# A change to a kernel

A Trainium2 kernel in raw Bass. Each change is traced through the code before it is run; then its result is given, and at the end why.

## The inputs

The reference program's inputs, by name, type and shape:

~~~text
L0_attn_a_inputs_q: float32 [8, 512, 256]
L0_attn_a_Wq: float32 [256, 256]
L0_attn_a_bq: float32 [256]
L0_attn_a_Wk: float32 [256, 256]
L0_attn_a_bk: float32 [256]
L0_attn_a_Wv: float32 [256, 256]
L0_attn_a_bv: float32 [256]
L0_attn_a_Wo: float32 [256, 256]
L0_attn_a_bo: float32 [256]
L0_attn_b_in_proj_w: float32 [1024, 256]
L0_attn_b_conv_w: float32 [512, 512, 4]
L0_attn_b_conv_b: float32 [512]
L0_attn_b_dt_w: float32 [512, 512]
L0_attn_b_dt_b: float32 [512]
L0_attn_b_A_log: float32 [512, 16]
L0_attn_b_D: float32 [512]
L0_attn_b_B_w: float32 [16, 512]
L0_attn_b_C_w: float32 [16, 512]
L0_attn_b_out_w: float32 [256, 512]
L0_ffn_Wr: float32 [256, 8]
L0_ffn_br: float32 [8]
L0_ffn_W1: float32 [8, 256, 512]
L0_ffn_b1: float32 [8, 512]
L0_ffn_W2: float32 [8, 512, 256]
L0_ffn_b2: float32 [8, 256]
~~~

## The kernel

This version passes the check below. Parts that the changes do not touch are left out, as marked.

~~~python
from contextlib import ExitStack
import concourse.bass as bass
from concourse import mybir
P = 128
BATCH, SEQ, D = 8, 512, 256
TOK = BATCH * SEQ
NCH = TOK // P
CPB = SEQ // P
KD = D // P
HEAD = 16
E, HID = 8, 512
KH = HID // P
DI, NS, TAPS = 512, 16, 4
KI = DI // P
TILES = NCH + E - 1
PAD = TAPS - 1
LN_EPS, NORM_EPS = 1e-5, 1e-6
F32 = mybir.dt.float32
F32R = mybir.dt.float32r
I32 = mybir.dt.int32
U32 = mybir.dt.uint32
ALU = mybir.AluOpType
ACT = mybir.ActivationFunctionType
AX = mybir.AxisListType
ds = bass.DynSlice
CONV_AT = (2, 3, 4, 5, 11, 12, 13, 15)
OUT_AT = (7, 8)
DT_AT = (17, 19, 21, 23)
BC_AT = 24
Z_AT = (25, 27, 28, 29)
U_AT = (2, 3, 7, 8)
TH_AT = (9, 10, 11, 12)
ZTH_AT = (13, 14, 15, 15)
POOL_C = (1, 3, 5, 7, 9, 11, 13, 15)
NPC, NVC = len(POOL_C), NS - len(POOL_C)
def pool_c(st):
    return sum(s < st for s in POOL_C)
C_ID, C_TRI, C_ONE, C_BLK = 0, P, 2 * P, 3 * P
C_RST = 4 * P
C_THR = C_RST + E * NCH
C_DESC = C_THR + NCH
C_IOTA = C_DESC + E
C_STK = C_IOTA + 40
C_ALL = C_STK + 32
def build(nc, T):
    with ExitStack() as ctx:
        sems = {}
        def S(name):
            if name not in sems:
                sems[name] = ctx.enter_context(nc.semaphore(name))
            return sems[name]
        def sb(name, shape, dt=F32):
            return ctx.enter_context(nc.sbuf_tensor(name, shape, dt))
        x = sb("x", [P, NCH, D])
        cst = sb("cst", [P, C_ALL])
        stats = sb("stats", [P, NCH, 6])
        mean, rstd = sb("mean", [P, NCH]), sb("rstd", [P, NCH])
        nw = [sb(f"nw{i}", [P, NCH]) for i in range(4)]
        ident = cst[:, C_ID:C_ID + P]
        tri, ones = cst[:, C_TRI:C_TRI + P], cst[:, C_ONE:C_ONE + P]
        blk = cst[:, C_BLK:C_BLK + P]
        tapw = sb("tapw", [P, TAPS, KD, DI])
        zw = sb("zw", [P, KD, DI])
        dtw = sb("dtw", [P, KI, DI])
        bcw = sb("bcw", [P, KI, 2 * NS])
# ... lines 66 to 78 left out
        AR = 34000
        arena = sb("arena", [P, AR])
        class Space:
            def __init__(self, at):
                self.at = at
            def take(self, n):
                v = arena[:, self.at:self.at + n]
                self.at += n
                assert self.at <= AR, self.at
                return v
# ... lines 89 to 92 left out
        FEED = fs.at
# ... lines 94 to 97 left out
        bo = s.take(D)
        bq = s.take(KD)
        a_xn = s.take(CPB * D).rearrange("p (c d) -> p c d", c=CPB)
        a_xt = s.take(KD * SEQ).rearrange("p (k t) -> p k t", k=KD)
        a_eq = s.take(KD * SEQ).rearrange("p (k t) -> p k t", k=KD)
        a_rq = s.take(KD * SEQ).rearrange("p (k t) -> p k t", k=KD)
        a_qf = s.take(KD * SEQ).rearrange("p (k t) -> p k t", k=KD)
        a_k = s.take(CPB * D).rearrange("p (c d) -> p c d", c=CPB)
        a_ek = s.take(CPB * D).rearrange("p (c d) -> p c d", c=CPB)
        a_v = s.take(CPB * KD * (P + 1)).rearrange("p (c k n) -> p c k n", c=CPB, k=KD)
        a_kv = s.take(KD * P).rearrange("p (k n) -> p k n", k=KD)
        a_z = s.take(KD * P).rearrange("p (k n) -> p k n", k=KD)
        a_nr = s.take(KD * SEQ).rearrange("p (k t) -> p k t", k=KD)
        a_o = s.take(KD * SEQ).rearrange("p (k t) -> p k t", k=KD)
        a_y = s.take(CPB * D).rearrange("p (c d) -> p c d", c=CPB)
        s = Space(FEED)
        f_xn = s.take(NCH * D).rearrange("p (c d) -> p c d", c=NCH)
        f_gather = f_xn
# ... lines 116 to 144 left out
        ps = [ctx.enter_context(nc.psum_tensor(f"ps{i}", [P, 512], F32)) for i in range(8)]
        xs = nc.dram_tensor("sorted_rows", (TILES * P, D), F32, kind="Internal").ap()
        ys = [nc.dram_tensor(f"sorted_results{r}", (TILES * P, D), F32, kind="Internal").ap() for r in range(2)]
        block = ctx.enter_context(nc.Block())
        def row(c):
            return ds(c, 1) if not isinstance(c, int) else slice(c, c + 1)
        def load_ffn(eng, r):
            for e in range(E):
                eng.dma_start(w1[:, e], T["W1"][e].rearrange("(k p) h -> p k h", p=P)).then_inc(S(f"ld_ffn{r}"), 16)
                eng.dma_start(w2[:, e], T["W2"][e].rearrange("(k p) d -> p k d", p=P)).then_inc(S(f"ld_ffn{r}"), 16)
            eng.dma_start(b2, T["b2"].partition_broadcast(P)).then_inc(S(f"ld_ffn{r}"), 16)
        LD_FFN = 16 * (2 * E + 1)
        @block.sync
        def _(sp):
            xin = T["x"].rearrange("b (c p) d -> p b c d", p=P)
            sp.dma_start(cst[:, :], T["cst"]).then_inc(S("ld_cst"), 16)
            for b in range(BATCH):
                sp.dma_start(x[:, b * CPB:(b + 1) * CPB, :], xin[:, b]).then_inc(S(f"ld_x{min(b, 1)}"), 16)
            sp.wait_ge(S("ld_x1"), 16 * (BATCH - 1))
            load_ffn(sp, 0)
            sp.wait_ge(S("a_xupd"), BATCH)
            sp.dma_start(ipw, T["ip_x"].rearrange("(k p) d -> p k d", p=P)).then_inc(S("ld_ipw"), 16)
            for k in range(TAPS):
                if k:
                    sp.wait_ge(S("tap_mm"), KD * k)
                sp.dma_start(cw, T["conv"][k].rearrange("(k p) d -> p k d", p=P)).then_inc(S(f"ld_cw{k}"), 16)
            def tiles_loop(r):
                def at(j):
                    return xs[j * P:(j + 1) * P] if isinstance(j, int) else xs[ds(j * P, P)]
                def load(j, par):
                    sp.dma_start(t_x[par], at(j)).then_inc(S(f"f{r}_x{par}"), 16)
                H = TILES // 2
                sp.wait_ge(S(f"f{r}_scat"), 16 * NCH)
                load(0, 0)
                load(1, 1)
                def turn(i, more):
                    sp.wait_ge(S(f"f{r}_tr0"), i + 1)
                    load(2 * i + 2, 0)
                    if more:
                        sp.wait_ge(S(f"f{r}_tr1"), i + 1)
                        load(2 * i + 3, 1)
                turn(0, True)
                with sp.Fori(1, H - 1) as i:
                    turn(i, True)
                turn(H - 1, False)
            tiles_loop(0)
            sp.wait_ge(S("m_xupd"), 2 * BATCH)
            load_ffn(sp, 1)
            tiles_loop(1)
            out = T["out"].rearrange("b (c p) d -> p b c d", p=P)
            for b in range(BATCH):
                sp.wait_ge(S("f1_xupd"), b + 1)
                sp.dma_start(out[:, b], x[:, b * CPB:(b + 1) * CPB, :]).then_inc(S("out_done"), 16)
            sp.wait_ge(S("out_done"), 16 * BATCH)
        @block.gpsimd
        def _(g):
            g.memset(a_y, 0.0).then_inc(S("zero"), 1)
            g.wait_ge(S("zero"), 1)
            z = a_y.rearrange("p c d -> p (c d)")[:, 0:D]
            g.dma_start(xs.rearrange("(n p) d -> p n d", p=P), z.unsqueeze(1).to_broadcast([P, TILES, D]))\
                .then_inc(S("xs_zeroed"), 16)
            g.memset(a_v[:, :, :, P:P + 1], 1.0).then_inc(S("a_vone"), 1)
            def scatter(r):
                g.wait_ge(S(f"f{r}_pos"), 1)
                if r == 0:
                    g.wait_ge(S("xs_zeroed"), 16)
                for c in range(NCH):
                    g.indirect_dma_start(out=xs, out_offset=bass.IndirectOffsetOnAxis(ap=pos[:, c:c + 1], axis=0),
                                         in_=f_xn[:, c, :], in_offset=None).then_inc(S(f"f{r}_scat"), 16)
            def store_tiles(r):
                def store(j, par, n):
                    g.wait_ge(S(f"f{r}_y{par}"), n)
                    g.dma_start(ys[r][j * P:(j + 1) * P] if isinstance(j, int) else ys[r][ds(j * P, P)],
                                t_y[par]).then_inc(S(f"f{r}_st{par}"), 16)
                H = TILES // 2
                store(0, 0, 1)
                store(1, 1, 1)
                with g.Fori(1, H) as i:
                    store(2 * i, 0, i + 1)
                    store(2 * i + 1, 1, i + 1)
                store(TILES - 1, 0, H + 1)
            def gather(r):
                g.wait_ge(S(f"f{r}_st0"), 16 * (TILES - TILES // 2))
                g.wait_ge(S(f"f{r}_st1"), 16 * (TILES // 2))
                for c in range(NCH):
                    g.indirect_dma_start(out=f_gather[:, c, :], out_offset=None, in_=ys[r],
                                         in_offset=bass.IndirectOffsetOnAxis(ap=pos[:, c:c + 1], axis=0))\
                        .then_inc(S(f"f_g{c // CPB}"), 16)
            scatter(0)
            store_tiles(0)
            gather(0)
            g.wait_ge(S("f0_xupd"), BATCH)
            for a in m_a:
                g.memset(a[:, :, 0:1], 0.0).then_inc(S("m_zero"), 1)
            g.memset(m_xt[:, :, 0:PAD], 0.0).then_inc(S("m_zero"), 1)
            def pairs(b):
                for p in range(NS // 2):
                    n = 2 * p
                    for st in (n, n + 1):
                        if st in POOL_C:
                            g.wait_ge(S("m_scan"), NS * b + st + 1)
                            g.wait_ge(S("m_cs"), NPC * b + pool_c(st) + 1)
                            g.tensor_tensor(m_b[st % 4], m_b[st % 4], m_c.unsqueeze(1).to_broadcast([P, KI, SEQ]),
                                            ALU.mult).then_inc(S("m_cp"), 1)
                    g.wait_ge(S("m_c"), NVC * b + n + 2 - pool_c(n + 2))
                    g.wait_ge(S("m_cp"), NPC * b + pool_c(n + 2))
                    g.wait_ge(S("m_nsum"), (NS // 2) * b + p)
                    g.tensor_tensor(m_q, m_b[n % 4], m_b[(n + 1) % 4], ALU.add).then_inc(S("m_q"), 1)
            pairs(0)
            with g.Fori(1, BATCH) as b:
                pairs(b)
            scatter(1)
            store_tiles(1)
            gather(1)
        @block.scalar
        def _(a):
            a.dma_start(wqkv[:, :, 0:D], T["Wq"].rearrange("(k p) n -> p k n", p=P)).then_inc(S("ld_a"), 16)
            a.dma_start(wqkv[:, :, D:2 * D], T["Wk"].rearrange("(k p) n -> p k n", p=P)).then_inc(S("ld_a"), 16)
            a.dma_start(wqkv[:, :, 2 * D:3 * D], T["Wv"].rearrange("(k p) n -> p k n", p=P)).then_inc(S("ld_a"), 16)
            a.dma_start(wo, T["Wo"].rearrange("(k p) n -> p k n", p=P)).then_inc(S("ld_a"), 16)
            a.dma_start(bkv, T["bkv"].partition_broadcast(P)).then_inc(S("ld_a"), 16)
            a.dma_start(bo, T["bo"].partition_broadcast(P)).then_inc(S("ld_a"), 16)
            a.dma_start(bq, T["bq"]).then_inc(S("ld_a"), 16)
            a.dma_start(wr[:, :, :], T["Wr"].rearrange("(k p) e -> p k e", p=P)).then_inc(S("ld_r"), 16)
            a.dma_start(br[:, :], T["br"].partition_broadcast(P)).then_inc(S("ld_r"), 16)
            a.dma_start(b1t[:, :, :], T["b1"]).then_inc(S("ld_r"), 16)
            a.wait_ge(S("ld_x1"), 16 * (BATCH - 1))
            for dst, name in ((zw, "zw"), (dtw, "dtw"), (bcw, "bcw"), (outw, "outw")):
                a.dma_start(dst[:, :, :], T[name].rearrange("(k p) n -> p k n", p=P)).then_inc(S("ld_m"), 16)
            a.dma_start(a_neg[:, :, :], T["A_log"]).then_inc(S("ld_m"), 16)
            a.dma_start(mvec[:, :, :], T["mvec"]).then_inc(S("ld_m"), 16)
            def xt_copy(b):
                a.wait_ge(S("a_tr"), b + 1)
                a.wait_ge(S("a_kvp"), CPB * b)
                for k in range(KD):
                    last = a.activation(a_xt[:, k, :], ps[k][:, :], ACT.Copy)
                last.then_inc(S("a_xt"), 1)
            def attention(b, more):
                a.wait_ge(S("a_q"), b + 1)
                a.wait_ge(S("a_qf"), b)
                for k in range(KD):
                    last = a.activation(a_eq[:, k, :], ps[2 + k][:, :], ACT.Exp, bias=bq[:, k:k + 1])
                last.then_inc(S("a_eq"), 1)
                a.wait_ge(S("a_kb"), CPB * b + CPB)
                a.wait_ge(S("a_kf"), b)
                a.activation(a_ek, a_k, ACT.Exp).then_inc(S("a_ek"), 1)
                if more:
                    xt_copy(b + 1)
            a.wait_ge(S("ld_a"), 16 * 7)
            xt_copy(0)
            attention(0, True)
            with a.Fori(1, BATCH - 1) as b:
                attention(b, True)
            attention(BATCH - 1, False)
            def feed(r):
                for b in range(BATCH):
                    a.wait_ge(S(f"f{r}_tr"), b + 1)
                    if b >= 2:
                        a.wait_ge(S(f"f{r}_lgmm"), b - 1)
                    for k in range(KD):
                        last = a.activation(f_xt[b % 2][:, k, :], ps[2 * (b % 2) + k][:, :], ACT.Copy)
                    last.then_inc(S(f"f{r}_xt"), 1)
                a.wait_ge(S(f"f{r}_lg"), 1)
                a.activation(r_ex, r_lg, ACT.Exp).then_inc(S(f"f{r}_ex"), 1)
                if r == 0:
                    for k in range(TAPS):
                        for d in range(KD):
                            n = KD * k + d
                            a.wait_ge(S("tap_mm"), n + 1)
                            a.activation(tapw[:, k, d, :], ps[n % 2][:, :], ACT.Copy).then_inc(S("tapw"), 1)
                    a.wait_ge(S("ld_m"), 16 * 6)
                    a.activation(a_neg[:, :, :], a_neg[:, :, :], ACT.Exp).then_inc(S("m_aexp"), 1)
                    a.wait_ge(S("m_aexp"), 1)
                    a.activation(a_neg[:, :, :], a_neg[:, :, :], ACT.Copy, scale=-1.0).then_inc(S("m_aexp"), 1)
                    a.activation(mvec[:, 1, :], mvec[:, 1, :], ACT.Copy, scale=0.5).then_inc(S("m_aexp"), 1)
                def xt(par, n):
                    a.wait_ge(S(f"f{r}_tr{par}"), n + 1)
                    a.wait_ge(S(f"f{r}_h{par}"), n)
                    a.activation(t_xt[par], ps[par][:, 0:KD * P].rearrange("p (k t) -> p k t", k=KD), ACT.Copy)\
                        .then_inc(S(f"f{r}_xt{par}"), 1)
                def relu(e, par, n):
                    a.wait_ge(S(f"f{r}_ht{par}"), n + 1)
                    a.wait_ge(S(f"f{r}_ymm{par}"), n)
                    for k in range(KH):
                        last = a.activation(t_ht[par][:, k, :], ps[4 + par][:, k * P:(k + 1) * P], ACT.Relu,
                                            bias=b1t[:, row(e), k:k + 1].rearrange("p a b -> p (a b)"))
                    last.then_inc(S(f"f{r}_relu{par}"), 1)
                def expert(j):
                    return a.value_load(tile_e[0:1, ds(j, 1)] if not isinstance(j, int) else tile_e[0:1, j:j + 1],
                                        min_val=0, max_val=E - 1)
                H = TILES // 2
                a.wait_ge(S(f"f{r}_pos"), 1)
                xt(0, 0)
                xt(1, 0)
                def turn(i, more):
                    relu(expert(2 * i), 0, i)
                    xt(0, i + 1)
                    relu(expert(2 * i + 1), 1, i)
                    if more:
                        xt(1, i + 1)
                turn(0, True)
                with a.Fori(1, H - 1) as i:
                    turn(i, True)
                turn(H - 1, False)
                relu(expert(TILES - 1), 0, H)
# ... lines 350 to 362 left out
            def m_thevac(n, par, o):
                a.wait_ge(S("m_dmm"), KI * n + o + 1)
                a.activation(m_dt[par][:, o, :], ps[o % 2][:, :], ACT.Tanh, bias=mvec[:, 1, o:o + 1], scale=0.5)\
                    .then_inc(S("m_th"), 1)
            def m_bchi(n, par):
                a.wait_ge(S("m_bcmm"), n + 1)
                a.activation(m_bc[par][0:2 * NS, :], ps[0][0:2 * NS, :], ACT.Copy).then_inc(S("m_bchi"), 1)
            def m_zevac(n, par, o):
                a.wait_ge(S("m_zmm"), KI * n + o + 1)
                a.activation(m_sz[par][:, o, :], ps[(o + 1) % 2][:, :], ACT.Tanh, scale=0.5).then_inc(S("m_zth"), 1)
            def m_pre(n, par, st):
# ... lines 374 to 381 left out
                if st in ZTH_AT:
                    for o in range(KI):
                        if ZTH_AT[o] == st:
                            m_zevac(n, par, o)
            def m_scan(b, par, more):
                for st in range(NS):
                    n = NS * b + st
# ... lines 389 to 396 left out
                    a.wait_ge(S("m_db"), n + 1)
                    a.activation(m_b[st % 4], m_b[st % 4], ACT.Copy, bias=1e-6).then_inc(S("m_eps"), 1)
                    if st in POOL_C:
                        a.wait_ge(S("m_cb"), n + 1)
                        a.wait_ge(S("m_cp"), NPC * b + pool_c(st))
                        a.activation(m_c, ps[3][:, :], ACT.Copy).then_inc(S("m_cs"), 1)
                    if more:
                        m_pre(b + 1, 1 - par, st)
# ... lines 405 to 416 left out
        def _(v):
            chain = S("v_chain")
            count = [0]
            def link(ins):
                count[0] += 1
                ins.then_inc(chain, 1)
                v.wait_ge(chain, count[0])
            def row_stats(c):
                return v.bn_stats(out=stats[:, row(c), :].rearrange("p a s -> p (a s)"),
                                  in_=x[:, row(c), :].rearrange("p a d -> p (a d)"))
            def layer_norm_scales(r):
                me, m2e, mo, m2o = stats[:, :, 1], stats[:, :, 2], stats[:, :, 4], stats[:, :, 5]
                d, q, var, t = [w[:, :] for w in nw]
                v.tensor_tensor(d, me, mo, ALU.subtract)
                v.tensor_tensor(q, me, mo, ALU.add)
                link(v.tensor_tensor(t, m2e, m2o, ALU.add))
                v.tensor_scalar(mean[:, :], q, 0.5, None, ALU.mult)
                link(v.tensor_scalar(var, t, 1.0 / D, LN_EPS, ALU.mult, ALU.add))
                link(v.tensor_tensor(q, d, d, ALU.mult))
                link(v.scalar_tensor_tensor(out=d, in0=q, scalar=0.25, in1=var, op0=ALU.mult, op1=ALU.add))
                y = rstd[:, :]
                link(v.tensor_scalar(y.bitcast(I32), d.bitcast(I32), -0.5, 1597463007.0, ALU.mult, ALU.add))
                for _ in range(4):
                    link(v.tensor_tensor(q, y, y, ALU.mult))
                    link(v.scalar_tensor_tensor(out=t, in0=q, scalar=-0.5, in1=d, op0=ALU.mult, op1=ALU.mult))
                    link(v.scalar_tensor_tensor(out=y, in0=t, scalar=1.5, in1=y, op0=ALU.add, op1=ALU.mult))
            def ln_apply(out, c):
                return v.tensor_scalar(out, x[:, row(c), :].rearrange("p a d -> p (a d)"), mean[:, row(c)],
                                       rstd[:, row(c)], ALU.subtract, ALU.mult)
            v.wait_ge(S("ld_cst"), 16)
            for c in range(NCH):
                if c == 0:
                    v.wait_ge(S("ld_x0"), 16)
                if c == CPB:
                    v.wait_ge(S("ld_x1"), 16 * (BATCH - 1))
                last = row_stats(c)
            link(last)
            layer_norm_scales("a")
            def a_norm(b):
                v.wait_ge(S("a_tr"), b)
                for c in range(CPB):
                    last = ln_apply(a_xn[:, c, :], CPB * b + c)
                last.then_inc(S("a_xn"), 1)
            def a_project(b, more):
                v.wait_ge(S("a_eq"), b + 1)
                for k in range(KD):
                    last = v.tensor_scalar(a_rq[:, k, :], ps[2 + k][:, :], bq[:, k:k + 1], 0.0, ALU.add, ALU.max)
                last.then_inc(S("a_rq"), 1)
                if more:
                    a_norm(b + 1)
                if not (isinstance(b, int) and b == 0):
                    v.wait_ge(S("a_kvmm"), b)
                for c in range(CPB):
                    v.wait_ge(S("a_kvp"), CPB * b + c + 1)
                    v.tensor_tensor(a_v[:, c, :, 0:P], ps[4 + c % 2][:, D:2 * D].rearrange("p (k n) -> p k n", k=KD),
                                    bkv[:, D:2 * D].rearrange("p (k n) -> p k n", k=KD), ALU.add)
                    v.tensor_tensor(a_k[:, c, :], ps[4 + c % 2][:, 0:D], bkv[:, 0:D], ALU.add).then_inc(S("a_kb"), 1)
                v.wait_ge(S("a_ek"), b + 1)
                v.tensor_scalar(a_ek, a_ek, 1.0, None, ALU.min).then_inc(S("a_ekmin"), 1)
                v.wait_ge(S("a_ekmin"), b + 1)
                v.scalar_tensor_tensor(out=a_k, in0=a_k, scalar=0.0, in1=a_ek, op0=ALU.max, op1=ALU.add)\
                    .then_inc(S("a_kf"), 1)
            def a_normalise(b):
                v.wait_ge(S("a_on"), b + 1)
                for k in range(KD):
                    last = v.tensor_scalar(a_nr[:, k, :], ps[4 + k][:, :], NORM_EPS, None, ALU.max)
                last.then_inc(S("a_nmax"), 1)
                v.wait_ge(S("a_nmax"), b + 1)
                v.reciprocal(a_nr, a_nr).then_inc(S("a_nrec"), 1)
                v.wait_ge(S("a_nrec"), b + 1)
                for k in range(KD):
                    last = v.tensor_tensor(a_o[:, k, :], ps[2 + k][:, :], a_nr[:, k, :], ALU.mult)
                last.then_inc(S("a_o"), 1)
            def a_qfeature(b):
                v.wait_ge(S("a_eq"), b + 1)
                v.wait_ge(S("a_on"), b)
                v.scalar_tensor_tensor(out=a_qf, in0=a_eq, scalar=1.0, in1=a_rq, op0=ALU.min, op1=ALU.add)\
                    .then_inc(S("a_qf"), 1)
            def a_mask(b):
                v.wait_ge(S("a_kvmm"), b + 1)
                for k in range(KD):
                    g = ps[0][:, k * (P + 1):(k + 1) * (P + 1)]
                    v.tensor_tensor(a_kv[:, k, :], g[:, 0:P], blk, ALU.mult)
                    last = v.tensor_scalar(a_z[:, k, :], blk, g[:, P:P + 1], None, ALU.mult)
                last.then_inc(S("a_mask"), 1)
            def a_update(b):
                v.wait_ge(S("a_ymm"), b + 1)
                for h in range(2):
                    last = v.tensor_tensor(a_y[:, 2 * h:2 * h + 2, :],
                                           ps[6 + h][:, :].rearrange("p (c d) -> p c d", c=2),
                                           bo.unsqueeze(1).to_broadcast([P, 2, D]), ALU.add)
                last.then_inc(S("a_yb"), 1)
                v.wait_ge(S("a_yb"), b + 1)
                xv = x[:, ds(CPB * b, CPB) if not isinstance(b, int) else slice(CPB * b, CPB * b + CPB), :]
                v.tensor_tensor(xv, xv, a_y, ALU.add).then_inc(S("a_xadd"), 1)
                v.wait_ge(S("a_xadd"), b + 1)
                for c in range(CPB):
                    last = row_stats(CPB * b + c)
                last.then_inc(S("a_xupd"), 1)
            def attention(b, before, more):
                a_project(b, more)
                if before:
                    a_normalise(b - 1)
                a_qfeature(b)
                a_mask(b)
                if before:
                    a_update(b - 1)
            v.wait_ge(S("ld_a"), 16 * 7)
            v.wait_ge(S("a_vone"), 1)
            v.wait_ge(S("xs_zeroed"), 16)
            a_norm(0)
            attention(0, False, True)
            with v.Fori(1, BATCH - 1) as b:
                attention(b, True, True)
            attention(BATCH - 1, True, False)
            a_normalise(BATCH - 1)
            a_update(BATCH - 1)
            def feed(r, updated, n_updated):
                v.wait_ge(S(updated), n_updated)
                layer_norm_scales(f"f{r}")
                for c in range(NCH):
                    last = ln_apply(f_xn[:, c, :], c)
                    if c % CPB == CPB - 1:
# ... lines 540 to 580 left out
                link(v.tensor_reduce(r_te40, c2, AX.X, ALU.add))
                v.tensor_scalar(tile_e[:, :], r_te40, float(E - 1), None, ALU.min).then_inc(S(f"f{r}_pos"), 1)
                def hid(par, n):
                    v.wait_ge(S(f"f{r}_h{par}"), n + 1)
                    v.wait_ge(S(f"f{r}_ht{par}"), n)
                    v.tensor_copy(t_h[par], ps[2 + par][:, :]).then_inc(S(f"f{r}_hc{par}"), 1)
# ... lines 587 to 593 left out
                H = TILES // 2
# ... lines 595 to 617 left out
            v.wait_ge(S("f0_xupd"), BATCH)
            v.wait_ge(S("m_zero"), 3)
            v.tensor_copy(stack[:, :], cst[0:4 * NS, C_STK:C_STK + 2 * NS]).then_inc(S("m_stack"), 1)
            layer_norm_scales("m")
            v.wait_ge(S("m_aexp"), 3)
            link(v.tensor_scalar(far[:, :], a_neg[:, :, :].rearrange("p k s -> p (k s)"), -5.0, None, ALU.is_lt))
            v.tensor_reduce(far_sum[:, :], far[:, :], AX.X, ALU.add).then_inc(S("m_far"), 1)
            v.wait_ge(S("m_farsum"), 1)
            link(v.tensor_copy(far_flag[:, :], ps[7][:, 0:1]))
            def m_norm(n):
                v.wait_ge(S("m_tr"), n)
                for c in range(CPB):
                    last = ln_apply(m_xn[:, c, :], CPB * n + c)
                last.then_inc(S("m_xn"), 1)
            def m_dtw(n, par):
                v.wait_ge(S("m_th"), KI * n + KI)
                v.tensor_scalar(m_dt[par], m_dt[par], 1.0, 0.5, ALU.add, ALU.mult).then_inc(S("m_dt0"), 1)
                v.wait_ge(S("m_dt0"), n + 1)
                v.tensor_scalar(m_dt[par], m_dt[par], 1e-4, 1.0, ALU.max, ALU.min).then_inc(S("m_dt1"), 1)
                v.wait_ge(S("m_dt1"), n + 1)
                v.tensor_tensor(m_w, m_dt[par], m_u[par], ALU.mult).then_inc(S("m_w"), 1)
            def m_bclo(n, par):
                v.wait_ge(S("m_bchi"), n + 1)
                v.tensor_tensor(m_bc[par][2 * NS:4 * NS, :], ps[0][0:2 * NS, :], m_bc[par][0:2 * NS, :].bitcast(F32),
                                ALU.subtract).then_inc(S("m_bclo"), 1)
            def m_gate(n, par, o):
                v.wait_ge(S("m_zth"), KI * n + o + 1)
                v.scalar_tensor_tensor(out=m_sz[par][:, o, :], in0=m_sz[par][:, o, :], scalar=1.0,
                                       in1=ps[(o + 1) % 2][:, :], op0=ALU.add, op1=ALU.mult).then_inc(S("m_sz"), 1)
            def m_final(b, par):
                v.wait_ge(S("m_nsum"), (NS // 2) * (b + 1))
# ... lines 649 to 737 left out
        def _(t):
            def turned(bank, src, k, n):
                return t.transpose(bank, src[:, k * P:(k + 1) * P], ident)
            def a_turn(b):
                t.wait_ge(S("a_xn"), b + 1)
                t.wait_ge(S("a_xt"), b)
                t.wait_ge(S("a_mask"), b)
                for k in range(KD):
                    for c in range(CPB):
                        last = turned(ps[k][:, c * P:(c + 1) * P], a_xn[:, c, :], k, c)
                last.then_inc(S("a_tr"), 1)
            def a_project(b):
                t.wait_ge(S("a_xt"), b + 1)
                if not (isinstance(b, int) and b == 0):
                    t.wait_ge(S("a_qf"), b)
                for m in range(KD):
                    for k in range(KD):
                        last = t.matmul(ps[2 + m][:, :], wqkv[:, k, m * P:(m + 1) * P], a_xt[:, k, :],
                                        start=(k == 0), stop=(k == KD - 1))
                last.then_inc(S("a_q"), 1)
                for c in range(CPB):
                    t.wait_ge(S("a_kb"), CPB * b + max(c - 1, 0))
                    for k in range(KD):
                        last = t.matmul(ps[4 + c % 2][:, :], a_xt[:, k, c * P:(c + 1) * P], wqkv[:, k, D:3 * D],
                                        start=(k == 0), stop=(k == KD - 1))
                    last.then_inc(S("a_kvp"), 1)
            def a_attend(b):
                t.wait_ge(S("a_qf"), b + 1)
                t.wait_ge(S("a_mask"), b + 1)
                for k in range(KD):
                    t.matmul(ps[2 + k][:, :], a_kv[:, k, :], a_qf[:, k, :], start=True, stop=True)
                    last = t.matmul(ps[4 + k][:, :], a_z[:, k, :], a_qf[:, k, :], start=True, stop=True)
                last.then_inc(S("a_on"), 1)
            def a_kvmm(b):
                t.wait_ge(S("a_kf"), b + 1)
                for k in range(KD):
                    for c in range(CPB):
                        last = t.matmul(ps[0][:, k * (P + 1):(k + 1) * (P + 1)], a_k[:, c, k * P:(k + 1) * P],
                                        a_v[:, c, k, :], start=(c == 0), stop=(c == CPB - 1))
                last.then_inc(S("a_kvmm"), 1)
            def a_out(b):
                t.wait_ge(S("a_o"), b + 1)
                for c in range(CPB):
                    for k in range(KD):
                        last = t.matmul(ps[6 + c // 2][:, (c % 2) * D:(c % 2) * D + D], a_o[:, k, c * P:(c + 1) * P],
                                        wo[:, k, :], start=(k == 0), stop=(k == KD - 1))
                last.then_inc(S("a_ymm"), 1)
            def attention(b, before, more):
                a_project(b)
                if before:
                    t.wait_ge(S("a_rq"), b + 1)
                    t.wait_ge(S("a_eq"), b + 1)
                    t.wait_ge(S("a_kb"), CPB * b + CPB)
                    a_attend(b - 1)
                a_kvmm(b)
                if before:
                    a_out(b - 1)
                if more:
                    a_turn(b + 1)
            t.wait_ge(S("ld_cst"), 16)
            t.wait_ge(S("ld_a"), 16 * 7)
            t.wait_ge(S("a_vone"), 1)
            a_turn(0)
            attention(0, False, True)
            with t.Fori(1, BATCH - 1) as b:
                attention(b, True, True)
            attention(BATCH - 1, True, False)
            a_attend(BATCH - 1)
            a_out(BATCH - 1)
            def feed(r):
                t.wait_ge(S("ld_r"), 16 * 3)
                if r == 0:
# ... lines 810 to 845 left out
                def expert(j):
                    return t.value_load(tile_e[0:1, ds(j, 1)] if not isinstance(j, int) else tile_e[0:1, j:j + 1],
                                        min_val=0, max_val=E - 1)
# ... lines 849 to 872 left out
                H = TILES // 2
# ... lines 874 to 974 left out
            def spread_b(b, par, st):
                t.wait_ge(S("m_db"), NS * b + st)
                t.matmul(ps[2][:, :], stack[:, st:st + 1].to_broadcast([4 * NS, P]), m_bc[par][:, :],
                         start=True, stop=True).then_inc(S("m_bb"), 1)
            def spread_c(b, par, st):
                t.wait_ge(S("m_c"), NVC * b + st - pool_c(st))
                t.wait_ge(S("m_cs"), NPC * b + pool_c(st))
                t.matmul(ps[3][:, :], stack[:, NS + st:NS + st + 1].to_broadcast([4 * NS, P]), m_bc[par][:, :],
                         start=True, stop=True).then_inc(S("m_cb"), 1)
# ... lines 984 to 1024 left out
def kernel(**inputs):
# ... lines 1026 to 1029 left out
    def a(name):
        return np.asarray(inputs[name])
    def cols(v):
        return v.reshape(-1, P).T
    cst = np.zeros((P, C_ALL), np.float32)
# ... lines 1035 to 1044 left out
    B = "L0_attn_b_"
# ... lines 1046 to 1065 left out
    T, feed = {}, {}
    for name, v in arrays.items():
        v = np.ascontiguousarray(v)
        feed[f"in_{name}"] = v
        T[name] = nc.dram_tensor(f"in_{name}", v.shape, mb.dt.from_np(v.dtype), kind="ExternalInput").ap()
    T["out"] = nc.dram_tensor("out_x", (BATCH, SEQ, D), mb.dt.float32, kind="ExternalOutput").ap()
# ... lines 1072 to 1075 left out
~~~

## The check

Each version is built for the chip and then run in the instruction-level simulator with its race detector on. The run must end, and the outputs must be finite and agree with the reference within bounds. A version can fail by a data race, a semaphore race, a deadlock, NaN or inf, wrong values, a read of memory that it has not written, or a refusal by the build. The simulator fills memory that was never written with NaN and refuses most reads of bytes that still belong to an earlier tile.

## Change 1, to the kernel above

~~~diff
--- before.py
+++ after.py
@@ -8,6 +8,7 @@
 CPB = SEQ // P
 KD = D // P
 HEAD = 16
+HPT = P // HEAD
 E, HID = 8, 512
 KH = HID // P
 DI, NS, TAPS = 512, 16, 4
@@ -35,6 +36,7 @@
 NPC, NVC = len(POOL_C), NS - len(POOL_C)
 def pool_c(st):
     return sum(s < st for s in POOL_C)
+AT_BANKS = ((6, 0, 3), (7, 3, 3), (1, 6, 2))
 C_ID, C_TRI, C_ONE, C_BLK = 0, P, 2 * P, 3 * P
 C_RST = 4 * P
 C_THR = C_RST + E * NCH
@@ -59,6 +61,7 @@
         ident = cst[:, C_ID:C_ID + P]
         tri, ones = cst[:, C_TRI:C_TRI + P], cst[:, C_ONE:C_ONE + P]
         blk = cst[:, C_BLK:C_BLK + P]
+        heads = cst[:, C_BLK:C_BLK + P].rearrange("p (h m) -> p h m", h=HPT)[:, :, 0]
         tapw = sb("tapw", [P, TAPS, KD, DI])
         zw = sb("zw", [P, KD, DI])
         dtw = sb("dtw", [P, KI, DI])
@@ -105,11 +108,11 @@
         a_k = s.take(CPB * D).rearrange("p (c d) -> p c d", c=CPB)
         a_ek = s.take(CPB * D).rearrange("p (c d) -> p c d", c=CPB)
         a_v = s.take(CPB * KD * (P + 1)).rearrange("p (c k n) -> p c k n", c=CPB, k=KD)
-        a_kv = s.take(KD * P).rearrange("p (k n) -> p k n", k=KD)
-        a_z = s.take(KD * P).rearrange("p (k n) -> p k n", k=KD)
-        a_nr = s.take(KD * SEQ).rearrange("p (k t) -> p k t", k=KD)
-        a_o = s.take(KD * SEQ).rearrange("p (k t) -> p k t", k=KD)
-        a_y = s.take(CPB * D).rearrange("p (c d) -> p c d", c=CPB)
+        a_kv = s.take(KD * (P + HPT)).rearrange("p (k n) -> p k n", k=KD)
+        a_nr = s.take(CPB * KD * HPT)
+        a_o = s.take(CPB * D).rearrange("p (c d) -> p c d", c=CPB)
+        a_ot = s.take(KD * SEQ).rearrange("p (k t) -> p k t", k=KD)
+        zeros = s.take(D)
         s = Space(FEED)
         f_xn = s.take(NCH * D).rearrange("p (c d) -> p c d", c=NCH)
         f_gather = f_xn
@@ -157,12 +160,14 @@
         @block.sync
         def _(sp):
             xin = T["x"].rearrange("b (c p) d -> p b c d", p=P)
-            sp.dma_start(cst[:, :], T["cst"]).then_inc(S("ld_cst"), 16)
             for b in range(BATCH):
+                if b == 1:
+                    sp.dma_start(cst[:, :], T["cst"]).then_inc(S("ld_cst"), 16)
                 sp.dma_start(x[:, b * CPB:(b + 1) * CPB, :], xin[:, b]).then_inc(S(f"ld_x{min(b, 1)}"), 16)
             sp.wait_ge(S("ld_x1"), 16 * (BATCH - 1))
             load_ffn(sp, 0)
             sp.wait_ge(S("a_xupd"), BATCH)
+            sp.wait_ge(S("xs_zeroed"), 16)
             sp.dma_start(ipw, T["ip_x"].rearrange("(k p) d -> p k d", p=P)).then_inc(S("ld_ipw"), 16)
             for k in range(TAPS):
                 if k:
@@ -198,12 +203,20 @@
             sp.wait_ge(S("out_done"), 16 * BATCH)
         @block.gpsimd
         def _(g):
-            g.memset(a_y, 0.0).then_inc(S("zero"), 1)
+            g.memset(a_v[:, :, :, P:P + 1], 1.0).then_inc(S("a_vone"), 1)
+            g.memset(zeros, 0.0).then_inc(S("zero"), 1)
             g.wait_ge(S("zero"), 1)
-            z = a_y.rearrange("p c d -> p (c d)")[:, 0:D]
-            g.dma_start(xs.rearrange("(n p) d -> p n d", p=P), z.unsqueeze(1).to_broadcast([P, TILES, D]))\
+            g.wait_ge(S("ld_x1"), 16 * (BATCH - 1))
+            g.dma_start(xs.rearrange("(n p) d -> p n d", p=P), zeros.unsqueeze(1).to_broadcast([P, TILES, D]))\
                 .then_inc(S("xs_zeroed"), 16)
-            g.memset(a_v[:, :, :, P:P + 1], 1.0).then_inc(S("a_vone"), 1)
+            def a_bias(b):
+                g.wait_ge(S("a_xn"), b + 1)
+                xv = x[:, ds(CPB * b, CPB) if not isinstance(b, int) else slice(CPB * b, CPB * b + CPB), :]
+                g.tensor_tensor(xv, xv, bo.unsqueeze(1).to_broadcast([P, CPB, D]), ALU.add).then_inc(S("a_bias"), 1)
+            g.wait_ge(S("ld_a"), 16 * 7)
+            a_bias(0)
+            with g.Fori(1, BATCH) as b:
+                a_bias(b)
             def scatter(r):
                 g.wait_ge(S(f"f{r}_pos"), 1)
                 if r == 0:
@@ -275,27 +288,41 @@
             a.dma_start(mvec[:, :, :], T["mvec"]).then_inc(S("ld_m"), 16)
             def xt_copy(b):
                 a.wait_ge(S("a_tr"), b + 1)
-                a.wait_ge(S("a_kvp"), CPB * b)
+                if not (isinstance(b, int) and b == 0):
+                    a.wait_ge(S("a_kvp"), CPB * b)
                 for k in range(KD):
                     last = a.activation(a_xt[:, k, :], ps[k][:, :], ACT.Copy)
                 last.then_inc(S("a_xt"), 1)
-            def attention(b, more):
+            def attention(b, before, more):
                 a.wait_ge(S("a_q"), b + 1)
-                a.wait_ge(S("a_qf"), b)
+                if not (isinstance(b, int) and b == 0):
+                    a.wait_ge(S("a_qf"), b)
                 for k in range(KD):
-                    last = a.activation(a_eq[:, k, :], ps[2 + k][:, :], ACT.Exp, bias=bq[:, k:k + 1])
+                    a.activation(a_eq[:, k, :], ps[2 + k][:, :], ACT.Exp, bias=bq[:, k:k + 1])
+                    last = a.activation(a_rq[:, k, :], ps[2 + k][:, :], ACT.Relu, bias=bq[:, k:k + 1])
                 last.then_inc(S("a_eq"), 1)
+                if before:
+                    o_copy(b - 1)
                 a.wait_ge(S("a_kb"), CPB * b + CPB)
-                a.wait_ge(S("a_kf"), b)
+                if not (isinstance(b, int) and b == 0):
+                    a.wait_ge(S("a_kf"), b)
                 a.activation(a_ek, a_k, ACT.Exp).then_inc(S("a_ek"), 1)
                 if more:
                     xt_copy(b + 1)
+            def o_copy(b):
+                a.wait_ge(S("a_otr"), b + 1)
+                if not (isinstance(b, int) and b == 0):
+                    a.wait_ge(S("a_ymm"), b)
+                for k in range(KD):
+                    last = a.activation(a_ot[:, k, :], ps[2 + k][:, :], ACT.Copy)
+                last.then_inc(S("a_ot"), 1)
             a.wait_ge(S("ld_a"), 16 * 7)
             xt_copy(0)
-            attention(0, True)
+            attention(0, False, True)
             with a.Fori(1, BATCH - 1) as b:
-                attention(b, True)
-            attention(BATCH - 1, False)
+                attention(b, True, True)
+            attention(BATCH - 1, True, False)
+            o_copy(BATCH - 1)
             def feed(r):
                 for b in range(BATCH):
                     a.wait_ge(S(f"f{r}_tr"), b + 1)
@@ -424,17 +451,17 @@
             def row_stats(c):
                 return v.bn_stats(out=stats[:, row(c), :].rearrange("p a s -> p (a s)"),
                                   in_=x[:, row(c), :].rearrange("p a d -> p (a d)"))
-            def layer_norm_scales(r):
-                me, m2e, mo, m2o = stats[:, :, 1], stats[:, :, 2], stats[:, :, 4], stats[:, :, 5]
-                d, q, var, t = [w[:, :] for w in nw]
+            def layer_norm_scales(lo=0, hi=NCH):
+                me, m2e, mo, m2o = [stats[:, lo:hi, i] for i in (1, 2, 4, 5)]
+                d, q, var, t = [w[:, lo:hi] for w in nw]
                 v.tensor_tensor(d, me, mo, ALU.subtract)
                 v.tensor_tensor(q, me, mo, ALU.add)
                 link(v.tensor_tensor(t, m2e, m2o, ALU.add))
-                v.tensor_scalar(mean[:, :], q, 0.5, None, ALU.mult)
+                v.tensor_scalar(mean[:, lo:hi], q, 0.5, None, ALU.mult)
                 link(v.tensor_scalar(var, t, 1.0 / D, LN_EPS, ALU.mult, ALU.add))
                 link(v.tensor_tensor(q, d, d, ALU.mult))
                 link(v.scalar_tensor_tensor(out=d, in0=q, scalar=0.25, in1=var, op0=ALU.mult, op1=ALU.add))
-                y = rstd[:, :]
+                y = rstd[:, lo:hi]
                 link(v.tensor_scalar(y.bitcast(I32), d.bitcast(I32), -0.5, 1597463007.0, ALU.mult, ALU.add))
                 for _ in range(4):
                     link(v.tensor_tensor(q, y, y, ALU.mult))
@@ -443,27 +470,18 @@
             def ln_apply(out, c):
                 return v.tensor_scalar(out, x[:, row(c), :].rearrange("p a d -> p (a d)"), mean[:, row(c)],
                                        rstd[:, row(c)], ALU.subtract, ALU.mult)
-            v.wait_ge(S("ld_cst"), 16)
-            for c in range(NCH):
-                if c == 0:
-                    v.wait_ge(S("ld_x0"), 16)
-                if c == CPB:
-                    v.wait_ge(S("ld_x1"), 16 * (BATCH - 1))
-                last = row_stats(c)
-            link(last)
-            layer_norm_scales("a")
+            def first_stats(lo, hi):
+                for c in range(lo, hi):
+                    last = row_stats(c)
+                link(last)
+                layer_norm_scales(lo, hi)
             def a_norm(b):
-                v.wait_ge(S("a_tr"), b)
+                if not (isinstance(b, int) and b == 0):
+                    v.wait_ge(S("a_tr"), b)
                 for c in range(CPB):
                     last = ln_apply(a_xn[:, c, :], CPB * b + c)
                 last.then_inc(S("a_xn"), 1)
-            def a_project(b, more):
-                v.wait_ge(S("a_eq"), b + 1)
-                for k in range(KD):
-                    last = v.tensor_scalar(a_rq[:, k, :], ps[2 + k][:, :], bq[:, k:k + 1], 0.0, ALU.add, ALU.max)
-                last.then_inc(S("a_rq"), 1)
-                if more:
-                    a_norm(b + 1)
+            def a_kvbias(b):
                 if not (isinstance(b, int) and b == 0):
                     v.wait_ge(S("a_kvmm"), b)
                 for c in range(CPB):
@@ -471,69 +489,85 @@
                     v.tensor_tensor(a_v[:, c, :, 0:P], ps[4 + c % 2][:, D:2 * D].rearrange("p (k n) -> p k n", k=KD),
                                     bkv[:, D:2 * D].rearrange("p (k n) -> p k n", k=KD), ALU.add)
                     v.tensor_tensor(a_k[:, c, :], ps[4 + c % 2][:, 0:D], bkv[:, 0:D], ALU.add).then_inc(S("a_kb"), 1)
+            def a_kfeature(b):
                 v.wait_ge(S("a_ek"), b + 1)
                 v.tensor_scalar(a_ek, a_ek, 1.0, None, ALU.min).then_inc(S("a_ekmin"), 1)
                 v.wait_ge(S("a_ekmin"), b + 1)
                 v.scalar_tensor_tensor(out=a_k, in0=a_k, scalar=0.0, in1=a_ek, op0=ALU.max, op1=ALU.add)\
                     .then_inc(S("a_kf"), 1)
             def a_normalise(b):
-                v.wait_ge(S("a_on"), b + 1)
-                for k in range(KD):
-                    last = v.tensor_scalar(a_nr[:, k, :], ps[4 + k][:, :], NORM_EPS, None, ALU.max)
+                v.wait_ge(S("a_at"), b + 1)
+                if not (isinstance(b, int) and b == 0):
+                    v.wait_ge(S("a_otr"), b)
+                for bank, u0, n in AT_BANKS:
+                    g = ps[bank][:, 0:n * (P + HPT)].rearrange("p (u n) -> p u n", u=n)
+                    last = v.tensor_scalar(a_nr[:, u0 * HPT:(u0 + n) * HPT].rearrange("p (u h) -> p u h", u=n),
+                                           g[:, :, P:P + HPT], NORM_EPS, None, ALU.max)
                 last.then_inc(S("a_nmax"), 1)
                 v.wait_ge(S("a_nmax"), b + 1)
                 v.reciprocal(a_nr, a_nr).then_inc(S("a_nrec"), 1)
                 v.wait_ge(S("a_nrec"), b + 1)
-                for k in range(KD):
-                    last = v.tensor_tensor(a_o[:, k, :], ps[2 + k][:, :], a_nr[:, k, :], ALU.mult)
+                o = a_o.rearrange("p c (k h m) -> p (c k) h m", k=KD, h=HPT)
+                for bank, u0, n in AT_BANKS:
+                    g = ps[bank][:, 0:n * (P + HPT)].rearrange("p (u n) -> p u n", u=n)
+                    last = v.tensor_tensor(o[:, u0:u0 + n], g[:, :, 0:P].rearrange("p u (h m) -> p u h m", h=HPT),
+                                           a_nr[:, u0 * HPT:(u0 + n) * HPT].rearrange("p (u h) -> p u h", u=n)
+                                           .unsqueeze(3).to_broadcast([P, n, HPT, HEAD]), ALU.mult)
                 last.then_inc(S("a_o"), 1)
             def a_qfeature(b):
                 v.wait_ge(S("a_eq"), b + 1)
-                v.wait_ge(S("a_on"), b)
+                if not (isinstance(b, int) and b == 0):
+                    v.wait_ge(S("a_at"), b)
                 v.scalar_tensor_tensor(out=a_qf, in0=a_eq, scalar=1.0, in1=a_rq, op0=ALU.min, op1=ALU.add)\
                     .then_inc(S("a_qf"), 1)
             def a_mask(b):
                 v.wait_ge(S("a_kvmm"), b + 1)
                 for k in range(KD):
-                    g = ps[0][:, k * (P + 1):(k + 1) * (P + 1)]
-                    v.tensor_tensor(a_kv[:, k, :], g[:, 0:P], blk, ALU.mult)
-                    last = v.tensor_scalar(a_z[:, k, :], blk, g[:, P:P + 1], None, ALU.mult)
+                    g = ps[4][:, k * (P + 1):(k + 1) * (P + 1)]
+                    v.tensor_tensor(a_kv[:, k, 0:P], g[:, 0:P], blk, ALU.mult)
+                    last = v.tensor_scalar(a_kv[:, k, P:P + HPT], heads, g[:, P:P + 1], None, ALU.mult)
                 last.then_inc(S("a_mask"), 1)
             def a_update(b):
                 v.wait_ge(S("a_ymm"), b + 1)
+                v.wait_ge(S("a_bias"), b + 1)
                 for h in range(2):
-                    last = v.tensor_tensor(a_y[:, 2 * h:2 * h + 2, :],
-                                           ps[6 + h][:, :].rearrange("p (c d) -> p c d", c=2),
-                                           bo.unsqueeze(1).to_broadcast([P, 2, D]), ALU.add)
-                last.then_inc(S("a_yb"), 1)
-                v.wait_ge(S("a_yb"), b + 1)
-                xv = x[:, ds(CPB * b, CPB) if not isinstance(b, int) else slice(CPB * b, CPB * b + CPB), :]
-                v.tensor_tensor(xv, xv, a_y, ALU.add).then_inc(S("a_xadd"), 1)
+                    c = CPB * b + 2 * h
+                    xv = x[:, ds(c, 2) if not isinstance(b, int) else slice(c, c + 2), :]
+                    last = v.tensor_tensor(xv, ps[6 + h][:, :].rearrange("p (c d) -> p c d", c=2), xv, ALU.add)
+                last.then_inc(S("a_xadd"), 1)
                 v.wait_ge(S("a_xadd"), b + 1)
                 for c in range(CPB):
                     last = row_stats(CPB * b + c)
                 last.then_inc(S("a_xupd"), 1)
             def attention(b, before, more):
-                a_project(b, more)
+                if more:
+                    a_norm(b + 1)
                 if before:
                     a_normalise(b - 1)
+                a_kvbias(b)
                 a_qfeature(b)
-                a_mask(b)
+                a_kfeature(b)
                 if before:
                     a_update(b - 1)
+                a_mask(b)
+            v.wait_ge(S("ld_x0"), 16)
+            first_stats(0, CPB)
+            a_norm(0)
+            v.wait_ge(S("ld_x1"), 16 * (BATCH - 1))
+            first_stats(CPB, NCH)
             v.wait_ge(S("ld_a"), 16 * 7)
+            v.wait_ge(S("ld_cst"), 16)
             v.wait_ge(S("a_vone"), 1)
-            v.wait_ge(S("xs_zeroed"), 16)
-            a_norm(0)
             attention(0, False, True)
             with v.Fori(1, BATCH - 1) as b:
                 attention(b, True, True)
             attention(BATCH - 1, True, False)
             a_normalise(BATCH - 1)
             a_update(BATCH - 1)
+            v.wait_ge(S("xs_zeroed"), 16)
             def feed(r, updated, n_updated):
                 v.wait_ge(S(updated), n_updated)
-                layer_norm_scales(f"f{r}")
+                layer_norm_scales()
                 for c in range(NCH):
                     last = ln_apply(f_xn[:, c, :], c)
                     if c % CPB == CPB - 1:
@@ -618,7 +652,7 @@
             v.wait_ge(S("f0_xupd"), BATCH)
             v.wait_ge(S("m_zero"), 3)
             v.tensor_copy(stack[:, :], cst[0:4 * NS, C_STK:C_STK + 2 * NS]).then_inc(S("m_stack"), 1)
-            layer_norm_scales("m")
+            layer_norm_scales()
             v.wait_ge(S("m_aexp"), 3)
             link(v.tensor_scalar(far[:, :], a_neg[:, :, :].rearrange("p k s -> p (k s)"), -5.0, None, ALU.is_lt))
             v.tensor_reduce(far_sum[:, :], far[:, :], AX.X, ALU.add).then_inc(S("m_far"), 1)
@@ -740,23 +774,23 @@
                 return t.transpose(bank, src[:, k * P:(k + 1) * P], ident)
             def a_turn(b):
                 t.wait_ge(S("a_xn"), b + 1)
-                t.wait_ge(S("a_xt"), b)
-                t.wait_ge(S("a_mask"), b)
+                if not (isinstance(b, int) and b == 0):
+                    t.wait_ge(S("a_xt"), b)
                 for k in range(KD):
                     for c in range(CPB):
                         last = turned(ps[k][:, c * P:(c + 1) * P], a_xn[:, c, :], k, c)
                 last.then_inc(S("a_tr"), 1)
-            def a_project(b):
+            def a_query(b):
                 t.wait_ge(S("a_xt"), b + 1)
-                if not (isinstance(b, int) and b == 0):
-                    t.wait_ge(S("a_qf"), b)
                 for m in range(KD):
                     for k in range(KD):
                         last = t.matmul(ps[2 + m][:, :], wqkv[:, k, m * P:(m + 1) * P], a_xt[:, k, :],
                                         start=(k == 0), stop=(k == KD - 1))
                 last.then_inc(S("a_q"), 1)
+            def a_keyvalue(b):
                 for c in range(CPB):
-                    t.wait_ge(S("a_kb"), CPB * b + max(c - 1, 0))
+                    if c >= 2:
+                        t.wait_ge(S("a_kb"), CPB * b + c - 1)
                     for k in range(KD):
                         last = t.matmul(ps[4 + c % 2][:, :], a_xt[:, k, c * P:(c + 1) * P], wqkv[:, k, D:3 * D],
                                         start=(k == 0), stop=(k == KD - 1))
@@ -764,45 +798,57 @@
             def a_attend(b):
                 t.wait_ge(S("a_qf"), b + 1)
                 t.wait_ge(S("a_mask"), b + 1)
-                for k in range(KD):
-                    t.matmul(ps[2 + k][:, :], a_kv[:, k, :], a_qf[:, k, :], start=True, stop=True)
-                    last = t.matmul(ps[4 + k][:, :], a_z[:, k, :], a_qf[:, k, :], start=True, stop=True)
-                last.then_inc(S("a_on"), 1)
+                if not (isinstance(b, int) and b == 0):
+                    t.wait_ge(S("a_xadd"), b)
+                for bank, u0, n in AT_BANKS:
+                    for u in range(u0, u0 + n):
+                        c, k = u // KD, u % KD
+                        at = (u - u0) * (P + HPT)
+                        last = t.matmul(ps[bank][:, at:at + P + HPT], a_qf[:, k, c * P:(c + 1) * P], a_kv[:, k, :],
+                                        start=True, stop=True)
+                last.then_inc(S("a_at"), 1)
             def a_kvmm(b):
                 t.wait_ge(S("a_kf"), b + 1)
                 for k in range(KD):
                     for c in range(CPB):
-                        last = t.matmul(ps[0][:, k * (P + 1):(k + 1) * (P + 1)], a_k[:, c, k * P:(k + 1) * P],
+                        last = t.matmul(ps[4][:, k * (P + 1):(k + 1) * (P + 1)], a_k[:, c, k * P:(k + 1) * P],
                                         a_v[:, c, k, :], start=(c == 0), stop=(c == CPB - 1))
                 last.then_inc(S("a_kvmm"), 1)
+            def a_oturn(b, newest_q):
+                t.wait_ge(S("a_o"), b + 1)
+                t.wait_ge(S("a_eq"), newest_q + 1)
+                for k in range(KD):
+                    for c in range(CPB):
+                        last = turned(ps[2 + k][:, c * P:(c + 1) * P], a_o[:, c, :], k, c)
+                last.then_inc(S("a_otr"), 1)
             def a_out(b):
-                t.wait_ge(S("a_o"), b + 1)
+                t.wait_ge(S("a_ot"), b + 1)
                 for c in range(CPB):
                     for k in range(KD):
-                        last = t.matmul(ps[6 + c // 2][:, (c % 2) * D:(c % 2) * D + D], a_o[:, k, c * P:(c + 1) * P],
+                        last = t.matmul(ps[6 + c // 2][:, (c % 2) * D:(c % 2) * D + D], a_ot[:, k, c * P:(c + 1) * P],
                                         wo[:, k, :], start=(k == 0), stop=(k == KD - 1))
                 last.then_inc(S("a_ymm"), 1)
             def attention(b, before, more):
-                a_project(b)
+                a_query(b)
                 if before:
-                    t.wait_ge(S("a_rq"), b + 1)
-                    t.wait_ge(S("a_eq"), b + 1)
-                    t.wait_ge(S("a_kb"), CPB * b + CPB)
                     a_attend(b - 1)
-                a_kvmm(b)
+                a_keyvalue(b)
                 if before:
+                    a_oturn(b - 1, b)
                     a_out(b - 1)
                 if more:
                     a_turn(b + 1)
+                a_kvmm(b)
             t.wait_ge(S("ld_cst"), 16)
+            a_turn(0)
             t.wait_ge(S("ld_a"), 16 * 7)
             t.wait_ge(S("a_vone"), 1)
-            a_turn(0)
             attention(0, False, True)
             with t.Fori(1, BATCH - 1) as b:
                 attention(b, True, True)
             attention(BATCH - 1, True, False)
             a_attend(BATCH - 1)
+            a_oturn(BATCH - 1, BATCH - 1)
             a_out(BATCH - 1)
             def feed(r):
                 t.wait_ge(S("ld_r"), 16 * 3)
~~~

### Trace

1. The diff in order:
 - Adds `HPT` = 8 and `AT_BANKS` (banks 6, 7, 1 with 3, 3, 2 units), and `heads`, a [128, 8] stepped view of `blk`.
 - Arena: `a_kv` widens to 136 columns per k; `a_z` and `a_y` go; `a_nr` shrinks; `a_o` becomes token-major; `a_ot` and `zeros` are new.
 - sync: `cst` loads after batch 0 of x, and an `xs_zeroed` wait precedes `ipw`.
 - gpsimd: the zero DMA waits for `ld_x1`; `a_bias` adds `bo` into x.
 - scalar: a Relu writes `a_rq`; `o_copy` moves ps[2], ps[3] to `a_ot`.
 - vector: statistics in two parts, `a_kvbias`/`a_kfeature` split, new normalise, mask on ps[4], update straight into x.
 - tensor: new order query, attend, keyvalue, oturn, out, turn, kvmm; some waits removed.

2. Space. The old tail was 256+256+1024+1024+1024 = 3584 words. The new one is 272+64+1024+1024+256 = 2640. The arena use shrinks, and `zeros` lies inside bytes the old tail covered.

3. Is `zeros` overwritten before its DMA finishes reading? The FFN load ran beside attention before as well, so its targets cannot include the old tail without already colliding. Later arena writers: `ipw` and `cw` follow sync's `S("xs_zeroed"), 16`. Vector waits for the same before `feed`; scalar's `f_xt` follows `f0_tr`, and `scatter(0)` waits too. The lines placing `w1` and part of the feed are left out, but the printed waits cover the new reader.

4. Constants and start-up. `first_stats(0, CPB)` uses only x, after `ld_x0`. `blk` and `heads` are read after vector's `ld_cst` wait; `ident` after tensor's. The second call uses `lo:hi` = 4:32, disjoint from columns 0:4 used by `a_norm(0)`. Each `link` still follows each dependent operation.

5. Does `a_bias` change x before its statistics or normalisation read it? Trip 0 waits `a_xn` >= 1, signalled by the last `ln_apply` of block 0, after that block's statistics; blocks 4..31 are untouched. Trip 1 needs `a_xn` >= 2, issued after `first_stats(4, 32)` has linked. Trip 7 needs 8. `a_update(b)` waits `a_bias` >= b+1 before adding. `bo` is covered by `ld_a` 112. All operands are in SBUF, legal for this engine.

6. Banks 2 and 3. `a_query(b)` writes them; scalar reads twice and raises `a_eq`. `a_oturn(b-1, b)` waits `a_eq` >= b+1. `o_copy` reads them, and `a_out` waits `a_ot` before the next `a_query`. At b = 1 no `a_ot` has been seen, but `a_kvmm(0)` waited `a_kf` >= 1, which vector issued after its own wait for `a_eq` >= 1. The removed `a_qf` wait therefore leaves no gap.

7. Banks 4 and 5. `a_keyvalue(b)` has no wait at c = 0, 1. The previous reader of ps[4] is `a_mask(b-1)`; `a_attend(b-1)`, just before on the tensor queue, waits `a_mask` >= b. The reader of ps[5] finished before `a_kf` >= b, seen by `a_kvmm(b-1)`. Within the trip, c = 2 waits `a_kb` >= 4b+1 and c = 3 waits 4b+2, the release of chunks 0 and 1. `a_kvmm(b)` reuses ps[4] after `a_kf`, hence after all four biases. Width is 258 of 512 columns, and k = 1 starts its group only after k = 0 is complete, so clearing the bank's written bits costs nothing.

8. Banks 0, 1, 6, 7. Is bank 1 shared safely between turn and attend? `a_attend(b-1)` follows `a_query(b)`, which waited `a_xt` >= b+1, so scalar has emptied it. `a_turn(b+1)` follows `a_oturn`, whose `a_o` >= b means vector's read of bank 1 is over. The removed `a_mask` wait guarded bank 0, which kvmm no longer uses. For 6 and 7, `a_attend(b-1)` waits `a_xadd` >= b-1, meaning updates through b-2 have read them; `a_out(b-1)` follows `a_o`. Three units fill 408 columns, one bank each, as the Trainium skill's PSUM page requires. No bank is written while another engine may be reading it.

9. SBUF reuse.
 - `a_rq`, `a_eq`: scalar waits `a_qf` >= b.
 - `a_qf`: vector waits `a_at` >= b.
 - `a_kv`: `a_mask(b)` comes after `a_normalise(b-1)` waited `a_at` >= b.
 - `a_o`: waits `a_otr` >= b.
 - `a_ot`: waits `a_ymm` >= b.
 - `a_k`, `a_v`: wait `a_kvmm` >= b.
 - `a_xt`: `a_kvp` >= 4b; the query precedes on the in-order matmul queue.

10. Do the queues lock? At b = 1: tensor does query(1) on `a_xt` 2; attend(0) needs `a_qf` 1 and `a_mask` 1, given by vector trip 0. Vector normalises 0, then biases chunks as keyvalue(1) produces them. Scalar supplies `a_eq` 2 since `a_qf` is 1; oturn(0) follows `a_o` 1; scalar's `o_copy(0)` raises `a_ot`; out(0) raises `a_ymm`; turn(2) needs `a_xn` 3, which vector issued first in its trip. Scalar then passes `a_kb` 8, gives `a_ek` 2, vector gives `a_kf` 2, kvmm(1) runs, and vector's update(0) and mask(1) complete. In trip 0, tensor passes `a_kb` 1 because `a_norm(1)` needs only `a_tr` 1. At the end attend(7), oturn(7, 7), out(7) need `a_xadd` 7, `a_o` 8, `a_ot` 8, all supplied. Register waits of b-1 = 0 at b = 1 hold at once. No cycle.

11. Arithmetic. Attend computes tokens by [128 values, 8 denominators]; column 128+h sums q times key sum over head h, because `heads[:, h]` is column 16h of the block mask. u = 2c+k matches `p (c k) h m`, with strides 256 = 2·128 merging. The in1 broadcast has three free dimensions [n, 8, 16], fitting the three-dimension patterns that the skill's DVE operand page gives for `tensor_tensor`. It has one PSUM input, as has the update (PSUM plus x). Relu of q plus bias equals the old add and max. `bo` is added once, in `a_bias`, before the new row statistics.

12. All places close. The riskiest access is bank 1 shared by `a_turn` and `a_attend`, closed by `t.wait_ge(S("a_o"), b + 1)` and the `a_xt` wait. The remaining doubt is the left-out lines and the builder's acceptance of the new views. The forecast is that it passes.

Verdict before the run: it passes the check (chance of passing: 82 in 100).

### Result

The version passed the check.

## Why change 1 passed

A near version failed with a data race:

~~~text
RaceCondition: Single-core race (core 0)
WRITE(arena) without proper synchronization with prior op READ(arena) that updates xs_zeroed to 16, but this WRITE only waited on xs_zeroed >= 0. Both are SDMA packets (numbered per (queue, engine) ring, over the whole run, in the order their producers registered them): prior is packets on SWDGE queue 0 (qPoolDynamic) engines 0,1,2,3,4,5,6,7,8,9,10,11,12,13,14,15 (#0 on engine 0); current is packets on HWDGE queue of SP (qSPDynamicHW) engines 0,1,2,3,4,5,6,7,8,9,10,11,12,13,14,15 (#27 on engine 0): different DMA queues, and nothing but a waited semaphore orders packets across queues. Remedy: w [cut]
[cut]
~~~

From that version to this one:

~~~diff
--- before.py
+++ after.py
@@ -168,4 +168,5 @@
             load_ffn(sp, 0)
             sp.wait_ge(S("a_xupd"), BATCH)
+            sp.wait_ge(S("xs_zeroed"), 16)
             sp.dma_start(ipw, T["ip_x"].rearrange("(k p) d -> p k d", p=P)).then_inc(S("ld_ipw"), 16)
             for k in range(TAPS):
@@ -214,5 +215,4 @@
                 g.tensor_tensor(xv, xv, bo.unsqueeze(1).to_broadcast([P, CPB, D]), ALU.add).then_inc(S("a_bias"), 1)
             g.wait_ge(S("ld_a"), 16 * 7)
-            g.wait_ge(S("a_stats"), 1)
             a_bias(0)
             with g.Fori(1, BATCH) as b:
@@ -517,5 +517,6 @@
             def a_qfeature(b):
                 v.wait_ge(S("a_eq"), b + 1)
-                v.wait_ge(S("a_at"), b) if not (isinstance(b, int) and b == 0) else None
+                if not (isinstance(b, int) and b == 0):
+                    v.wait_ge(S("a_at"), b)
                 v.scalar_tensor_tensor(out=a_qf, in0=a_eq, scalar=1.0, in1=a_rq, op0=ALU.min, op1=ALU.add)\
                     .then_inc(S("a_qf"), 1)
@@ -555,5 +556,4 @@
             v.wait_ge(S("ld_x1"), 16 * (BATCH - 1))
             first_stats(CPB, NCH)
-            v.sem_inc(S("a_stats"), 1)
             v.wait_ge(S("ld_a"), 16 * 7)
             v.wait_ge(S("ld_cst"), 16)
~~~

The place that could most easily break is the source of the long zero-fill DMA. It reads `zeros` in the arena while the engines move on, and sync later loads `ipw` and `cw`, at least one of them into arena space by the message below.

In the earlier passing kernel, vector ran `v.wait_ge(S("xs_zeroed"), 16)` before `a_norm(0)`. Sync's `a_xupd` wait therefore also implied that the zero DMA had finished. Change 1 moves vector's wait behind attention, so `a_xupd` no longer implies it. The line that restores the order is sync's own `sp.wait_ge(S("xs_zeroed"), 16)`.

The near version lacks that line. Its message names the pair by queue: a prior arena READ on the Pool's SWDGE queue that updates `xs_zeroed` to 16, and an arena WRITE on SP's HWDGE queue that waited only for `xs_zeroed >= 0`. The write is likely the `ipw` load or the first `cw` load. The message names only `arena`, not the part of it, and the lines placing `ipw` and `cw` are left out.

The message states the deciding rule: nothing but a waited semaphore orders packets across queues. The Trainium skill's DMA page agrees, giving the completion semaphore as the only ordering available. A chip run of either version is not run.

The trace in hindsight. The forecast was right. Step 3 decided it: it asked whether `zeros` is overwritten while its DMA reads, and closed `ipw` and `cw` with sync's `S("xs_zeroed"), 16`, the very line the near version lacks. It rests partly on left-out lines for where the feed buffers lie, and says so. Recounted: 3584 and 2640 words, 258 and 408 columns, chunks 4:32, and waits 4b+1 and 4b+2 all hold. Step 12 ranked bank 1 as the riskiest access, while the near run shows the arena reuse was the place that broke. The result settles step 12's doubts about the builder and the left-out lines for this check.

To carry over. When a change moves a wait for a DMA's completion later on one engine, list the other queues that relied on it through a chain of semaphores, and check that each one writing the DMA's source bytes now waits for that completion itself or through a chain of semaphores that still implies it.
